# A change to a kernel

A Trainium2 kernel in raw Bass. Each change is traced through the code before it is run; then its result is given, and at the end why.

## The inputs

From the reference program:

~~~python
kernel_name = 'mk_prb_d1_jaxref_r4_fc8c6e'
_drawn_inputs = setup_inputs
def setup_inputs(seed: int=0):
    np.random.seed(seed)
    _w = jnp.asarray
    def _L0_attn_setup():
        import jax, jax.numpy as jnp
        import numpy as np
        H = 16
        D_IN = 512
        D_H = D_IN // H
        key = jax.random.key(seed)
        k1, k2, k3 = jax.random.split(key, 3)
        b, L = (2, 512)
        x = jax.random.normal(k1, (b, L, D_IN), dtype=jnp.float32)
        W_qkv = jax.random.normal(k2, (3 * D_IN, D_IN), dtype=jnp.float32) * D_IN ** (-0.5)
        W_o = jax.random.normal(k3, (D_IN, D_IN), dtype=jnp.float32) * D_IN ** (-0.5)
        return {'x': x, 'W_qkv': W_qkv, 'W_o': W_o}
    _L0_attn_in = _L0_attn_setup()
    def _L0_ffn_setup():
        import jax, jax.numpy as jnp
        import numpy as np
        EPS = 1e-06
        Q_B = 128.0
        def layer_norm(x):
            mean = jnp.mean(x, axis=-1, keepdims=True)
            var = jnp.var(x, axis=-1, keepdims=True)
            return (x - mean) / jnp.sqrt(var + EPS)
        def absmax_quant(x):
            gamma = jnp.max(jnp.abs(x), axis=-1, keepdims=True)
            x_hat = jnp.clip(x * Q_B / gamma, -Q_B + EPS, Q_B - EPS)
            return x_hat * gamma / Q_B
        def ternarize_weights(w):
            gamma = jnp.mean(jnp.abs(w))
            return jnp.sign(jnp.round(w / (gamma + EPS))) * gamma
        def bitlinear(x, w):
            xn = layer_norm(x)
            x_hat = xn + jax.lax.stop_gradient(absmax_quant(xn) - xn)
            w_hat = w + jax.lax.stop_gradient(ternarize_weights(w) - w)
            return jnp.einsum('bsd,od->bso', x_hat, w_hat)
        key = jax.random.key(seed)
        k1, k2, k3 = jax.random.split(key, 3)
        B, S, D = (4, 512, 512)
        x = jax.random.normal(k1, (B, S, D), dtype=jnp.float32)
        w_fc = jax.random.normal(k2, (4 * D, D), dtype=jnp.float32) / np.sqrt(D)
        w_proj = jax.random.normal(k3, (D, 4 * D), dtype=jnp.float32) / np.sqrt(4 * D)
        return {'x': x, 'w_fc': w_fc, 'w_proj': w_proj}
    _L0_ffn_in = _L0_ffn_setup()
    _d = {'L0_attn_x': _L0_attn_in['x'], 'L0_attn_W_qkv': _L0_attn_in['W_qkv'], 'L0_attn_W_o': _L0_attn_in['W_o'], 'L0_ffn_w_fc': _L0_ffn_in['w_fc'], 'L0_ffn_w_proj': _L0_ffn_in['w_proj']}
    _x0 = _d['L0_attn_x']
    _d['L0_attn_x'] = jax.random.normal(jax.random.fold_in(jax.random.key(seed), 1), (8, 1024, 512), dtype=_x0.dtype)
    del _x0
    return _d
def setup_inputs(seed=0):
    import zlib
    import numpy as np
    out = dict(_drawn_inputs(seed))
    spreads = {}
    factors = {}
    for name, (base, spread) in spreads.items():
        noise = np.random.default_rng([zlib.crc32(name.encode()), seed]).standard_normal(out[name].shape)
        drawn = base * np.exp(spread * noise) if base else spread * noise
        out[name] = jnp.asarray(drawn.astype(out[name].dtype))
    for name, factor in factors.items():
        out[name] = (out[name] * factor).astype(out[name].dtype)
    return out
~~~

## The kernel

This version passes the check below. Parts that the changes do not touch are left out, as marked.

~~~python
from contextlib import ExitStack
import concourse.bass as bass
from concourse import mybir
F32 = mybir.dt.float32
F32R = mybir.dt.float32r
F16 = mybir.dt.float16
ALU = mybir.AluOpType
ACT = mybir.ActivationFunctionType
AX = mybir.AxisListType
P = 128
B, L, D = 8, 1024, 512
H, DH = 16, 32
F = 4 * D
E3 = 3 * D
CD = D // P
CF = F // P
EPS_LN = 1e-5
EPS_BIT = 1e-6
TOP = 1024.0
BANK = 512
TT = 512
STEPS = B * L // TT
UNITS1 = CF // 2
THIRDS = E3 // BANK
HG = 4
GROUPS = B * H // HG
KT_N = L // P
UNITS = 2 * KT_N
STACK = 3 * DH
AUG = STACK + 2
HEAD = L * DH
POOLED = 6
def lin(g, k, c=0):
    if isinstance(g, int):
        return k * g + c
    r, a, o = g
    return r * (a * k) + (o * k + c)
def shift(g, d):
    return g + d if isinstance(g, int) else (g[0], g[1], g[2] + d)
def wait(eng, sem, value):
    if not isinstance(value, int) or value > 0:
        eng.wait_ge(sem, value)
def weight_stage(nc, W_qkv, W_o, w_fc, w_proj, keep):
    n_w = F * D
    with ExitStack() as ctx:
        sb = lambda name, shape, dt=F32: ctx.enter_context(nc.sbuf_tensor(name, shape, dt))
        sem = lambda name: ctx.enter_context(nc.semaphore(name))
# ... lines 48 to 56 left out
        part = sb("per_partition", [P, 4])
        total = sb("over_partitions", [P, 4])
        thr = sb("thresholds", [P, 6])
        ps = ctx.enter_context(nc.psum_tensor("weight_psum", [P, 4, BANK], F32))
        ps16 = ctx.enter_context(nc.psum_tensor("weight_psum16", [P, 3, 2 * BANK], F16))
        psw = ctx.enter_context(nc.psum_tensor("colsum_psum", [P, BANK], F32))
# ... lines 63 to 69 left out
        S = keep["scal"]
# ... lines 71 to 73 left out
        def _(sp):
            sp.dma_start(wqkv[:], W_qkv.rearrange("(j p) d -> p j d", p=P)).then_inc(ld["qkv"], 16)
            sp.dma_start(wfc[:], w_fc.rearrange("(j p) d -> p j d", p=P)).then_inc(ld["fc"], 16)
            sp.dma_start(wproj[:], w_proj.rearrange("(j p) f -> p j f", p=P)).then_inc(ld["proj"], 16)
            sp.dma_start(wo[:], W_o.rearrange("(j p) d -> p j d", p=P)).then_inc(ld["o"], 16)
        @block.gpsimd
        def _(pool):
            nc.gpsimd.memset(id32[:], 0.0)
            nc.gpsimd.memset(id16[:], 0.0).then_inc(ident, 1)
            pool.wait_ge(ident, 1)
            for m in (id32, id16):
                nc.gpsimd.affine_select(out=m[:], in_=m[:], compare_op=ALU.not_equal, fill=1.0, base=0,
                                        pattern=[[-1, P]], channel_multiplier=1).then_inc(ident, 1)
            for k, value in enumerate((-0.5, EPS_LN, EPS_BIT)):
                nc.gpsimd.memset(keep["powers"][:, 4 * k:4 * k + 4], value)
            nc.gpsimd.memset(ones16[:], 1.0)
            nc.gpsimd.memset(keep["ones32"][:], 1.0).then_inc(ident, 1)
            for k, op in enumerate((bass.bass_isa.ReduceOp.max, bass.bass_isa.ReduceOp.add, bass.bass_isa.ReduceOp.add)):
                pool.wait_ge(parts, k + 1)
                nc.gpsimd.partition_all_reduce(total[:, k:k + 1], part[:, k:k + 1], P, op).then_inc(reduced, 1)
# ... lines 94 to 139 left out
        def _(pe):
            pe.wait_ge(ident, 4)
            pe.wait_ge(ld["qkv"], 16)
            for u, (c, j) in enumerate(u32):
                wait(pe, free32, u - 3)
                for r in range(4):
                    last = nc.tensor.transpose(ps[:, u % 4, r * P:(r + 1) * P],
                                               wqkv[:, 4 * j + r, c * P:(c + 1) * P], id32[:])
                last.then_inc(full32, 1)
            def unit16(u, tiles):
                wait(pe, out16, u - 2)
                for r, tile in enumerate(tiles):
                    last = nc.tensor.transpose(ps16[:, u % 3, r * P:(r + 1) * P], tile, id16[:])
                last.then_inc(full16, 1)
            pe.wait_ge(tern, 1)
            for u in range(16):
                c, j = u % 4, u // 4
                unit16(u, [t1[:, 4 * j + r, c * P:(c + 1) * P] for r in range(4)])
            pe.wait_ge(tern, 2)
            for f in range(CF):
                unit16(16 + f, [t2[:, r, f * P:(f + 1) * P] for r in range(4)])
            pe.wait_ge(free32, len(u32))
            pe.wait_ge(ld["o"], 16)
            for c in range(CD):
                for r in range(4):
                    last = nc.tensor.transpose(ps[:, c, r * P:(r + 1) * P], wo[:, r, c * P:(c + 1) * P], id32[:])
                last.then_inc(wo_full, 1)
            pe.wait_ge(out16, 16 + CF)
            for f in range(CF):
                last = nc.tensor.matmul(psw[:], ones16[:], keep["t2T"][:, f, :], start=(f == 0), stop=(f == CF - 1))
            last.then_inc(cs_full, 1)
        @block.scalar
        def _(act):
            act.wait_ge(scaled, 1)
            for u, (c, j) in enumerate(u32):
                act.wait_ge(full32, u + 1)
                nc.scalar.activation(keep["wh"][:, c, j * BANK:(j + 1) * BANK], ps[:, u % 4, :], ACT.Copy,
                                     scale=S["scale"]).then_inc(hi_out, 1)
            for u in range(16):
                c, j = u % 4, u // 4
                act.wait_ge(full16, u + 1)
                nc.scalar.copy(keep["t1T"][:, c, j * 4 * P:(j + 1) * 4 * P], ps16[:, u % 3, 0:4 * P]).then_inc(out16, 1)
            for f in range(CF):
                act.wait_ge(full16, 16 + f + 1)
                nc.scalar.copy(keep["t2T"][:, f, :], ps16[:, (16 + f) % 3, 0:4 * P]).then_inc(out16, 1)
def token_stage(nc, x, qkv_dram, yx_dram, keep):
# ... lines 186 to 188 left out
    with ExitStack() as ctx:
        sb = lambda name, shape, dt=F32: ctx.enter_context(nc.sbuf_tensor(name, shape, dt))
        sem = lambda name: ctx.enter_context(nc.semaphore(name))
# ... lines 192 to 208 left out
        psA = ctx.enter_context(nc.psum_tensor("psA", [P, 4, BANK], F32))
        psB = ctx.enter_context(nc.psum_tensor("psB", [P, 2, BANK], F32))
        psC = ctx.enter_context(nc.psum_tensor("psC", [P, 2, BANK], F32))
# ... lines 212 to 222 left out
        S = keep["scal"]
        block = ctx.enter_context(nc.Block())
        last_adds = UNITS1 - 1
        PS = 9
        VS = 6
        def steps(eng, body):
            body(0, 0, True)
            body(1, 1, True)
            with eng.Fori(1, STEPS // 2 - 1) as n:
                body((n, 2, 0), 0, True)
                body((n, 2, 1), 1, True)
            body(STEPS - 2, 0, True)
            body(STEPS - 1, 1, False)
        def turn(t, k):
            return k * (t // 2) if isinstance(t, int) else t[0] * k + (t[2] // 2) * k
# ... lines 238 to 240 left out
        def _(sp):
            sp.dma_start(xs[:, 0], x_v[0]).then_inc(x_loaded[0], 16)
            def body(t, s, has_next):
                if has_next:
                    nxt = shift(t, 1)
                    wait(sp, y_stored[1 - s], turn(nxt, 16))
                    sp.dma_start(xs[:, 1 - s], x_v[at(nxt)]).then_inc(x_loaded[1 - s], 16)
                for i in range(4):
                    sp.wait_ge(b_out, lin(t, 12, 3 * i + 3))
                    sp.dma_start(qkv_v[at(t)][:, i, :], qkv[:, i % 2, :]).then_inc(qkv_stored[i % 2], 16)
                sp.wait_ge(y_ready, lin(t, 4, 4))
                sp.dma_start(yx_v[at(t)], xs[:, s]).then_inc(y_stored[s], 16)
            steps(sp, body)
            for k in range(2):
                sp.wait_ge(y_stored[k], 16 * STEPS // 2)
                sp.wait_ge(qkv_stored[k], 16 * STEPS * 2)
        @block.gpsimd
        def _(pool):
            def norm(t, s):
                k = [0]
                def link(ins):
                    k[0] += 1
                    ins.then_inc(pool_step, 1)
                    pool.wait_ge(pool_step, lin(t, PS, k[0]))
                var = mv[:, :, 1]
                v1, r1, a, v2, v2e, r2 = (sm[:, j, :] for j in range(6))
                pool.wait_ge(mv_ready, lin(t, 1, 1))
                link(nc.gpsimd.tensor_tensor(v1, var, keep["powers"][:, 4:8], ALU.add))
                link(nc.gpsimd.tensor_tensor(r1, v1, keep["powers"][:, 0:4], ALU.pow))
                link(nc.gpsimd.tensor_tensor(a, var, r1, ALU.mult))
                link(nc.gpsimd.tensor_tensor(v2, a, r1, ALU.mult))
                link(nc.gpsimd.tensor_tensor(v2e, v2, keep["powers"][:, 8:12], ALU.add))
                link(nc.gpsimd.tensor_tensor(r2, v2e, keep["powers"][:, 0:4], ALU.pow))
                link(nc.gpsimd.tensor_tensor(sm[:, 6, :], r1, r2, ALU.mult))
                link(nc.gpsimd.tensor_tensor(a, v2e, r2, ALU.mult))
                link(nc.gpsimd.tensor_tensor(rc[:, s, :], a, S["unscale"].to_broadcast([P, 4]), ALU.mult))
            def body(t, s, has_next):
                if has_next:
                    norm(shift(t, 1), 1 - s)
                for j in range(1, UNITS1):
                    pool.wait_ge(g_ready, lin(t, UNITS1, j + 1))
                    if j == 1:
                        wait(pool, st_full, lin(t, 1))
                    else:
                        pool.wait_ge(g_added, lin(t, last_adds, j - 1))
                    nc.gpsimd.tensor_tensor(gacc[:], g[:, 0, :] if j == 1 else gacc[:], g[:, j % 4, :],
                                            ALU.add).then_inc(g_added, 1)
                pool.wait_ge(var_ready, lin(t, 1, 1))
                nc.gpsimd.tensor_tensor(st[:, 5, :], st[:, 4, :], keep["powers"][:, 0:4], ALU.pow).then_inc(rs_ready, 1)
            norm(0, 0)
            steps(pool, body)
        @block.vector
        def _(dve):
# ... lines 294 to 324 left out
            def body(t, s, has_next):
# ... lines 326 to 362 left out
                for i in range(4):
# ... lines 364 to 371 left out
                    nc.vector.scalar_tensor_tensor(xs[:, s, i, :], cen[:], st[:, 7, i:i + 1], xs[:, s, i, :],
                                                   ALU.mult, ALU.add).then_inc(y_ready, 1)
            stats(0, 0)
            normed(0, 0)
            low(0, 0)
            steps(dve, body)
        @block.scalar
        def _(act):
            def high(t, s):
                for c in range(CD):
                    act.wait_ge(t_full, lin(t, 4, c + 1))
                    nc.scalar.copy(xh[:, s, c, :], psC[:, (1 - s + c) % 2, :]).then_inc(xh_ready, 1)
            def square(t, j):
                act.wait_ge(g_ready, lin(t, UNITS1, j + 1))
                if j >= 2:
                    act.wait_ge(sq_added, lin(t, last_adds, max(j - 2, 1)))
                else:
                    wait(act, sq_added, lin(t, last_adds))
                nc.scalar.activation(sq[:, j % 2, :], g[:, j % 4, :], ACT.Square).then_inc(sq_ready, 1)
            def body(t, s, has_next):
                for j in range(UNITS1):
                    act.wait_ge(a_full, lin(t, UNITS1, j + 1))
                    if j >= 4:
                        act.wait_ge(hl_ready, lin(t, UNITS1, j - 3))
                        act.wait_ge(g_added, lin(t, last_adds, max(j - 4, 1)))
                    else:
                        wait(act, hl_ready, lin(t, UNITS1, j - 3))
                        wait(act, g_added, lin(t, last_adds, j - 3))
                    nc.scalar.activation(g[:, j % 4, :], psA[:, 2 * (j % 2):2 * (j % 2) + 2, :], ACT.Gelu,
                                         scale=S["gamma1"]).then_inc(g_ready, 1)
                    if j:
                        square(t, j - 1)
                square(t, UNITS1 - 1)
                for u in range(12):
                    i, third = divmod(u, THIRDS)
                    if u == 6 and has_next:
                        high(shift(t, 1), 1 - s)
                    act.wait_ge(b_full, lin(t, 12, u + 1))
                    if third == 0:
                        wait(act, qkv_stored[i % 2], lin(t, 32, 16 * (i // 2)))
                    act.wait_ge(pool_step, lin(t, PS, PS))
                    nc.scalar.activation(qkv[:, i % 2, third * BANK:(third + 1) * BANK], psB[:, u % 2, :], ACT.Copy,
                                         scale=rc[:, s, i:i + 1]).then_inc(b_out, 1)
            high(0, 0)
            steps(act, body)
        @block.tensor
        def _(pe):
            def transposes(t, s, first=False):
                pe.wait_ge(x2_ready, lin(t, 1, 1))
                for c in range(CD):
# ... lines 422 to 476 left out
                    last.then_inc(y_full, 1)
            transposes(0, 0, first=True)
            steps(pe, body)
MISC = {0: [("T", 0, 0), ("T", 0, 1), ("T", 0, 2), ("T", 0, 3)], 1: [("D", 1, 1)],
        2: [("T", 1, 0), ("T", 1, 1)], 3: [("T", 1, 2), ("T", 1, 3)],
        5: [("T", 2, 0), ("T", 2, 1), ("A", 0)], 6: [("T", 2, 2), ("T", 2, 3)],
        7: [("T", 3, 0), ("T", 3, 1)], 8: [("T", 3, 2), ("T", 3, 3), ("A", 1)],
        10: [("D", 0, 0)], 11: [("A", 2)], 14: [("A", 3)]}
MAXIMA = [0] + [5] * 12 + [4] + [0] * 2
BUILD = {1: (1, 2), 4: (1, 3), 8: (2, 0), 10: (2, 1)}
def attention_stage(nc, qkv_dram, ot_dram, keep):
    per_head = 2 * KT_N
    scale = DH ** -0.5
    blocks = qkv_dram.rearrange("t e -> (t e)").rearrange("(m h p x) -> m p h x", h=HG, p=P, x=HEAD // P)
    with ExitStack() as ctx:
        sb = lambda name, shape, dt=F32: ctx.enter_context(nc.sbuf_tensor(name, shape, dt))
        sem = lambda name: ctx.enter_context(nc.semaphore(name))
        qn = sb("q_rows", [P, HG, KT_N, DH])
        kn = sb("k_rows", [P, HG, KT_N, DH])
        v = sb("v_rows", [P, 2, HG, KT_N, DH])
        qs = sb("q_stack", [P, 2, KT_N, 3, DH])
        ks = sb("k_stack", [P, 2, KT_N, 3, DH])
        qT = sb("q_stackT", [P, 2, HG, L], F32R)
        kT = sb("k_stackT", [P, 2, HG, L], F32R)
        pr = sb("probs", [P, 8, HG, BANK])
        acc = sb("probs_sum", [P, 2, HG, BANK])
        oraw = sb("out_raw", [P, 2, BANK])
        rden = sb("inverse_denominators", [P, BANK])
        on = sb("out_normed", [P, 2, BANK])
        mx = sb("half_maxima", [P, HG, KT_N, 2])
        nm = sb("negated_maxima", [P, 2, KT_N])
        au = sb("maxima_parts", [P, 2, 2, KT_N])
        rows = sb("maxima_rows", [2 * KT_N, 2, P])
        psX = ctx.enter_context(nc.psum_tensor("scores_for_maxima", [P, 2, BANK], F32))
        psS = ctx.enter_context(nc.psum_tensor("scores", [P, 2, 2, BANK], F32))
        psO = ctx.enter_context(nc.psum_tensor("outputs", [P, BANK], F32))
        psM = ctx.enter_context(nc.psum_tensor("misc", [P, BANK], F32))
        qk_loaded, v_loaded = sem("qk_loaded"), [sem("v_loaded0"), sem("v_loaded1")]
        ones_set = sem("ones_set")
        hi_ready, lo_ready = sem("hi_ready"), sem("lo_ready")
# ... lines 517 to 519 left out
        aug_loaded = [sem(f"maxima_loaded{h}") for h in range(HG)]
        s_full, exp_done, pv_done = sem("scores_full"), sem("exp_done"), sem("pv_done")
        added = sem("probs_added")
        d_full, d_out, oraw_out, on_ready = sem("den_full"), sem("den_out"), sem("out_raw_ready"), sem("out_normed_ready")
        ot_stored = [sem("ot_stored0"), sem("ot_stored1")]
        block = ctx.enter_context(nc.Block())
        def slot(g):
            return g % 2 if isinstance(g, int) else g[2] % 2
# ... lines 528 to 531 left out
        def groups(eng, body):
            body(-1, False, True)
            body(0, True, True)
            with eng.Fori(0, (GROUPS - 4) // 2) as m:
                body((m, 2, 1), True, True)
                body((m, 2, 2), True, True)
            body(GROUPS - 3, True, True)
            body(GROUPS - 2, True, True)
            body(GROUPS - 1, True, False)
        def builds(g, w, nxt):
            ahead, h = BUILD.get(w, (0, 0))
            last = isinstance(g, int) and g + ahead >= GROUPS
            return (shift(g, ahead), h) if ahead and nxt and not last else None
        def misc(g, w, cur, nxt):
            first = isinstance(g, int) and g <= 0
            return [e for e in MISC.get(w, [])
                    if (e[0] != "D" and nxt) or (e[0] == "D" and cur and not (e[1] and first))]
        def freed(g, e):
            if e[0] == "T":
                return t_out, lin(shift(g, 1), 4 * HG, 4 * e[1] + e[2] + 1)
            if e[0] == "A":
                return rows_ready, lin(shift(g, 1), HG, e[1] + 1)
            return d_out, lin(shift(g, -e[1]), 2, e[2] + 1)
        @block.sync
        def _(sp):
            def load_block(dst, g, section):
                group = at(g)
                return sp.dma_start(dst.rearrange("p h i d -> p h (i d)"), blocks[group + (group // 4) * 8 + 4 * section])
            def load_qk(g):
                wait(sp, lo_ready, lin(g, 2 * HG))
                load_block(qn[:], g, 0).then_inc(qk_loaded, 16)
                load_block(kn[:], g, 1).then_inc(qk_loaded, 16)
            def load_maxima(g, h):
                sp.wait_ge(rows_ready, lin(g, HG, h + 1))
                sp.dma_start(qT[STACK:AUG, slot(g), h, :].bitcast(F32).rearrange("a (i c) -> a i c", c=P),
                             rows[:, h % 2, :]).then_inc(aug_loaded[h], 16)
            def store_ot(g, hf):
                sp.wait_ge(on_ready, lin(g, 2, hf + 1))
                sp.dma_start(ot_dram[at(g)][hf], on[:, hf, :]).then_inc(ot_stored[hf], 16)
            def body(g, cur, nxt):
                n = shift(g, 1)
                if nxt:
                    wait(sp, pv_done, lin(g, UNITS))
                    load_block(v[:, slot(n)], n, 2).then_inc(v_loaded[slot(n)], 16)
                for w in range(UNITS):
                    for e in misc(g, w, cur, nxt):
                        if e[0] == "A":
                            load_maxima(n, e[1])
                        elif e[0] == "D":
                            store_ot(shift(g, -e[1]), e[2])
                    if w == 5 and nxt and not (isinstance(g, int) and g == GROUPS - 2):
                        load_qk(shift(g, 2))
            load_qk(0)
            groups(sp, body)
            store_ot(GROUPS - 1, 1)
            for hf in range(2):
                sp.wait_ge(ot_stored[hf], 16 * GROUPS)
        @block.gpsimd
        def _(pool):
            nc.gpsimd.memset(qT[96:P, :, :, :].bitcast(F32), 0.0)
            nc.gpsimd.memset(kT[96:P, :, :, :].bitcast(F32), 1.0).then_inc(ones_set, 1)
            def body(g, cur, nxt):
                if not cur:
                    return
                for hf in range(2):
                    wait(pool, d_full, lin(g, 2, hf - 1))
                    for j in range(1, POOLED):
                        pool.wait_ge(exp_done, lin(g, 2 * UNITS, 2 * (8 * hf + j) + 2))
                        if j > 1:
                            pool.wait_ge(added, lin(g, 2 * (POOLED - 1), (POOLED - 1) * hf + j - 1))
                        nc.gpsimd.tensor_tensor(acc[:, hf], pr[:, 0] if j == 1 else acc[:, hf], pr[:, j],
                                                ALU.add).then_inc(added, 1)
            groups(pool, body)
        @block.scalar
        def _(act):
            def build(g, h):
                act.wait_ge(qk_loaded, lin(g, 32, 32))
                wait(act, t_full, lin(g, 4 * HG, 4 * h - 4))
                for src, dst, step in ((kn, ks, 2), (qn, qs, 1)):
                    hi = dst[:, h % 2].bitcast(F32R)[:, :, 0:step + 1:step, :]
                    nc.scalar.copy(hi, src[:, h].unsqueeze(2).to_broadcast([P, KT_N, 2, DH])).then_inc(hi_ready, 1)
            def exp(g, w, hp):
                act.wait_ge(s_full, lin(g, 2 * UNITS, 2 * w + hp + 1))
                if hp == 0:
                    j, q = w % 8, w // 8 - 1
                    wait(act, pv_done, lin(g, UNITS, w - 7))
                    if j < POOLED:
                        wait(act, added, lin(g, 2 * (POOLED - 1), (POOLED - 1) * q + max(j, 1)))
                    else:
                        wait(act, d_full, lin(g, 2, q + 1))
                nc.scalar.activation(pr[:, w % 8, 2 * hp:2 * hp + 2, :], psS[:, hp], ACT.Exp,
                                     scale=scale).then_inc(exp_done, 1)
            def evacuate(g, h, q):
                act.wait_ge(t_full, lin(g, 4 * HG, 4 * h + q + 1))
                dst = (kT, qT)[q // 2]
                nc.scalar.copy(dst[0:STACK, slot(g), h, (q % 2) * BANK:(q % 2 + 1) * BANK],
                               psM[0:STACK, :]).then_inc(t_out, 1)
            def out_raw(g, hf):
                act.wait_ge(pv_done, lin(g, UNITS, 8 * hf + 8))
                wait(act, on_ready, lin(g, 2, hf - 1))
                nc.scalar.copy(oraw[:, hf, :], psO[:]).then_inc(oraw_out, 1)
            def body(g, cur, nxt):
                n = shift(g, 1)
                for w in range(UNITS):
                    stacks = [e for e in misc(g, w, cur, nxt) if e[0] == "T"]
                    if cur:
                        exp(g, w, 0)
                    for e in stacks[:1]:
                        evacuate(n, e[1], e[2])
                    if cur:
                        exp(g, w, 1)
                    for e in stacks[1:]:
                        evacuate(n, e[1], e[2])
                    if builds(g, w, nxt):
                        build(*builds(g, w, nxt))
                    if cur and w == 0 and not (isinstance(g, int) and g == 0):
                        out_raw(shift(g, -1), 1)
                    if cur and w == 8:
                        out_raw(g, 0)
            build(0, 0)
            build(0, 1)
            groups(act, body)
            out_raw(GROUPS - 1, 1)
        @block.vector
        def _(dve):
            def build(g, h):
                for k, (src, dst, hi, lo) in enumerate(((kn, ks, 0, 1), (qn, qs, 0, 2))):
                    dve.wait_ge(hi_ready, lin(g, 2 * HG, 2 * h + k + 1))
                    nc.vector.tensor_tensor(dst[:, h % 2].bitcast(F32R)[:, :, lo, :], src[:, h], dst[:, h % 2, :, hi, :],
                                            ALU.subtract).then_inc(lo_ready, 1)
            def maximum(g, r):
                dve.wait_ge(x_full, lin(g, per_head * HG, r + 1))
                h, t, kh = r // per_head, r % per_head // 2, r % 2
                nc.vector.tensor_reduce(mx[:, h, t, kh:kh + 1], psX[:, r % 2, :], axis=AX.X, op=ALU.max).then_inc(max_done, 1)
            def split_maxima(g, h):
                dve.wait_ge(max_done, lin(g, per_head * HG, per_head * (h + 1)))
                wait(dve, a_full, lin(g, HG, h - 1))
                nc.vector.tensor_reduce(nm[:, h % 2, :], mx[:, h], axis=AX.X, op=ALU.max, negate=True).then_inc(aug_step, 1)
                dve.wait_ge(aug_step, lin(g, 3 * HG, 3 * h + 1))
                nc.vector.tensor_copy(au[:, h % 2, 0, :].bitcast(F32R), nm[:, h % 2, :]).then_inc(aug_step, 1)
                dve.wait_ge(aug_step, lin(g, 3 * HG, 3 * h + 2))
                nc.vector.tensor_tensor(au[:, h % 2, 1, :].bitcast(F32R), nm[:, h % 2, :], au[:, h % 2, 0, :],
                                        ALU.subtract).then_inc(aug_step, 1)
            def copy_rows(g, h):
                dve.wait_ge(a_full, lin(g, HG, h + 1))
                wait(dve, aug_loaded[h % 2 + 2 * (1 - h // 2)], lin(g, 16, 16 * (h // 2)))
                nc.vector.tensor_copy(rows[:, h % 2, :], psM[0:2 * KT_N, 0:P]).then_inc(rows_ready, 1)
            def normalise(g, hf):
                dve.wait_ge(d_full, lin(g, 2, hf + 1))
                wait(dve, on_ready, lin(g, 2, hf))
                nc.vector.reciprocal(rden[:], psM[:]).then_inc(d_out, 1)
                dve.wait_ge(d_out, lin(g, 2, hf + 1))
                dve.wait_ge(oraw_out, lin(g, 2, hf + 1))
                wait(dve, ot_stored[hf], lin(g, 16))
                nc.vector.tensor_tensor(on[:, hf, :], oraw[:, hf, :], rden[:], ALU.mult).then_inc(on_ready, 1)
            def body(g, cur, nxt):
                n = shift(g, 1)
                r = 0
                for w in range(UNITS):
                    for k in range(MAXIMA[w] if nxt else 0):
                        maximum(n, r)
                        r += 1
                        if r % per_head == 0:
                            split_maxima(n, r // per_head - 1)
                    for e in misc(g, w, cur, nxt):
                        finish(g, e)
                    if builds(g, w, nxt):
                        build(*builds(g, w, nxt))
            def finish(g, e):
                if e[0] == "A":
                    copy_rows(shift(g, 1), e[1])
                elif e[0] == "D":
                    normalise(shift(g, -e[1]), e[2])
            build(0, 0)
            build(0, 1)
            groups(dve, body)
            normalise(GROUPS - 1, 1)
        @block.tensor
        def _(pe):
            def scores(g, w, hp):
                hf, i = divmod(w, KT_N)
                wait(pe, exp_done, lin(g, 2 * UNITS, 2 * w + hp - 1))
                if w == 0:
                    if hp == 0:
                        pe.wait_ge(t_out, lin(g, 4 * HG, 4 * HG))
                    for h in (2 * hp, 2 * hp + 1):
                        pe.wait_ge(aug_loaded[h], lin(g, 16, 16))
                for k in range(2):
                    h = 2 * hp + k
                    last = nc.tensor.matmul(psS[:, hp, k, :], kT[0:AUG, slot(g), h, i * P:(i + 1) * P],
                                            qT[0:AUG, slot(g), h, hf * BANK:(hf + 1) * BANK], start=True, stop=True)
                last.then_inc(s_full, 1)
            def outputs(g, w, pair):
                hf, i = divmod(w, KT_N)
                if pair == 0:
                    pe.wait_ge(exp_done, lin(g, 2 * UNITS, 2 * w + 2))
                    if w == 0:
                        pe.wait_ge(v_loaded[slot(g)], turn(g, 16) + 16)
                    if i == 0:
                        wait(pe, oraw_out, lin(g, 2, hf))
                for h in (2 * pair, 2 * pair + 1):
                    last = nc.tensor.matmul(psO[32 * h:32 * h + 32, :], v[:, slot(g), h, i, :], pr[:, w % 8, h, :],
                                            start=(i == 0), stop=(i == KT_N - 1))
                if pair == 1:
                    last.then_inc(pv_done, 1)
            def max_scores(g, r):
                h, t, kh = r // per_head, r % per_head // 2, r % 2
                if r % per_head == 0:
                    pe.wait_ge(t_out, lin(g, 4 * HG, 4 * h + 4))
                wait(pe, max_done, lin(g, per_head * HG, r - 1))
                nc.tensor.matmul(psX[:, r % 2, :], qT[0:STACK, slot(g), h, t * P:(t + 1) * P],
                                 kT[0:STACK, slot(g), h, kh * BANK:(kh + 1) * BANK], start=True, stop=True).then_inc(x_full, 1)
            def transposes(g, h, q):
                pe.wait_ge(lo_ready, lin(g, 2 * HG, 2 * h + q // 2 + 1))
                src = (ks, qs)[q // 2][:, h % 2].rearrange("p i r d -> p i (r d)")
                for k in range(4):
                    last = nc.tensor.transpose(psM[0:STACK, k * P:(k + 1) * P], src[:, 4 * (q % 2) + k, :], keep["id32"][:])
                last.then_inc(t_full, 1)
            def maxima_rows(g, h):
                pe.wait_ge(aug_step, lin(g, 3 * HG, 3 * h + 3))
                nc.tensor.transpose(psM[0:2 * KT_N, 0:P], au[:, h % 2].rearrange("p a i -> p (a i)"),
                                    keep["id32"][:]).then_inc(a_full, 1)
            den_parts = KT_N - POOLED + 1
            def denominators(g, hf, k):
                if k == 0:
                    pe.wait_ge(exp_done, lin(g, 2 * UNITS, UNITS * (hf + 1)))
                part = pr[:, POOLED + k] if k < den_parts - 1 else acc[:, hf]
                if k == den_parts - 1:
                    pe.wait_ge(added, lin(g, 2 * (POOLED - 1), (POOLED - 1) * (hf + 1)))
                for h in range(HG):
                    last = nc.tensor.matmul(psM[32 * h:32 * h + 32, :], keep["ones32"][:, 0:32], part[:, h, :],
                                            start=(k == 0), stop=(k == den_parts - 1))
                if k == den_parts - 1:
                    last.then_inc(d_full, 1)
            def entry(g, e, before):
                if before:
                    wait(pe, *before)
                if e[0] == "T":
                    transposes(shift(g, 1), e[1], e[2])
                elif e[0] == "A":
                    maxima_rows(shift(g, 1), e[1])
                else:
                    denominators(shift(g, -e[1]), e[2], 0)
                return freed(g, e)
            def body(g, cur, nxt):
                n = shift(g, 1)
                first = isinstance(g, int) and g == 0
                before = None if isinstance(g, int) and g < 0 else freed(shift(g, -1), ("A", 3))
                for w in range(UNITS):
                    entries = misc(g, w, cur, nxt)
                    prev = (g, w - 1) if w else (shift(g, -1), UNITS - 1)
                    begin, todo = sum(MAXIMA[:w]), MAXIMA[w] if nxt else 0
                    for k in range(4):
                        if cur and k < 2:
                            scores(g, w, k)
                        if cur and k >= 2 and (w or not first):
                            outputs(*prev, k - 2)
                        if k < len(entries):
                            before = entry(g, entries[k], before)
                        for r in range(begin + todo * k // 4, begin + todo * (k + 1) // 4):
                            max_scores(n, r)
                        if entries and entries[0][0] == "D" and 1 <= k < den_parts:
                            denominators(shift(g, -entries[0][1]), entries[0][2], k)
            pe.wait_ge(ones_set, 1)
            groups(pe, body)
            for pair in range(2):
                outputs(GROUPS - 1, UNITS - 1, pair)
            wait(pe, *freed(GROUPS - 1, ("D", 0, 0)))
            for k in range(den_parts):
                denominators(GROUPS - 1, 1, k)
def output_stage(nc, ot_dram, yx_dram, out, keep):
    ot_v = ot_dram.rearrange("(b g) f p q -> b f p g q", g=HG)
    yx_v = yx_dram.rearrange("(b p f i) d -> b f p i d", p=P, f=2, i=4)
    out_v = out.rearrange("b (p f i) d -> b f p i d", p=P, f=2, i=4)
    with ExitStack() as ctx:
        sb = lambda name, shape, dt=F32: ctx.enter_context(nc.sbuf_tensor(name, shape, dt))
        sem = lambda name: ctx.enter_context(nc.semaphore(name))
        ot = sb("attention_out", [P, 2, HG, BANK])
        y = sb("x_plus_ffn", [P, 2, 4, D])
        ps = ctx.enter_context(nc.psum_tensor("projected", [P, 4, BANK], F32))
# ... lines 812 to 817 left out
        def _(sp):
            def load(b, f, k):
                sp.dma_start(ot[:, f], ot_v[b][f]).then_inc(loaded[f], 16)
                sp.dma_start(y[:, f], yx_v[b][f]).then_inc(y_loaded[f], 16)
            load(0, 0, 0)
            load(0, 1, 0)
            with sp.Fori(1, B) as b:
                for f in range(2):
                    sp.wait_ge(summed, b * 8 + (4 * f - 4))
                    sp.dma_start(out_v[b - 1][f], y[:, f]).then_inc(stored[f], 16)
                    sp.dma_start(ot[:, f], ot_v[b][f]).then_inc(loaded[f], 16)
                    sp.wait_ge(stored[f], b * 16)
                    sp.dma_start(y[:, f], yx_v[b][f]).then_inc(y_loaded[f], 16)
            for f in range(2):
                sp.wait_ge(summed, 8 * B - 4 + 4 * f)
                sp.dma_start(out_v[B - 1][f], y[:, f]).then_inc(stored[f], 16)
            for f in range(2):
                sp.wait_ge(stored[f], 16 * B)
        @block.tensor
        def _(pe):
            def body(b):
                for f in range(2):
                    pe.wait_ge(loaded[f], lin(b, 16, 16))
                    for i in range(4):
                        wait(pe, summed, lin(b, 8, 4 * f + i - 3))
                        for c in range(CD):
                            last = nc.tensor.matmul(ps[:, i, :], ot[:, f, c, i * P:(i + 1) * P], keep["woT"][:, c, :],
                                                    start=(c == 0), stop=(c == CD - 1))
                        last.then_inc(full, 1)
            body(0)
            with pe.Fori(1, B) as b:
                body((b, 1, 0))
        @block.vector
        def _(dve):
            with dve.Fori(0, B) as b:
                for f in range(2):
                    dve.wait_ge(y_loaded[f], b * 16 + 16)
                    for i in range(4):
                        dve.wait_ge(full, b * 8 + (4 * f + i + 1))
                        nc.vector.tensor_tensor(y[:, f, i, :], ps[:, i, :], y[:, f, i, :], ALU.add).then_inc(summed, 1)
def build(nc, x, W_qkv, W_o, w_fc, w_proj, out):
    qkv_dram = nc.dram_tensor("qkv_scratch", (B * L, E3), F32).ap()
    yx_dram = nc.dram_tensor("x_plus_ffn_scratch", (B * L, D), F32).ap()
    ot_dram = nc.dram_tensor("attention_scratch", (GROUPS, 2, P, BANK), F32).ap()
    with ExitStack() as ctx:
        sb = lambda name, shape, dt=F32: ctx.enter_context(nc.sbuf_tensor(name, shape, dt))
        keep = {
            "id32": sb("id32", [P, P]), "ones32": sb("ones32", [P, 32]), "powers": sb("powers_and_epsilons", [P, 12]),
            "woT": sb("woT", [P, CD, D]),
        }
        scalars = sb("scalars", [P, 8])
        names = ("scale", "unscale", "gamma1", "gamma2", "inv1", "ninv1", "gamma12")
        keep["scal"] = {k: scalars[:, j:j + 1] for j, k in enumerate(names)}
        with ExitStack() as weights:
            wsb = lambda name, shape, dt: weights.enter_context(nc.sbuf_tensor(name, shape, dt))
            keep["wh"] = wsb("wqkvT_hi", [P, CD, E3], F16)
            keep["wl"] = wsb("wqkvT_lo", [P, CD, E3], F16)
            keep["t1T"] = wsb("ternary_fcT", [P, CD, F], F16)
            keep["t2T"] = wsb("ternary_projT", [P, CF, D], F16)
            keep["colsum"] = wsb("ternary_proj_sums", [P, D], F32)
            weight_stage(nc, W_qkv, W_o, w_fc, w_proj, keep)
            token_stage(nc, x.rearrange("b l d -> (b l) d"), qkv_dram, yx_dram, keep)
        attention_stage(nc, qkv_dram, ot_dram, keep)
        output_stage(nc, ot_dram, yx_dram, out, keep)
_INS = ["L0_attn_x", "L0_attn_W_qkv", "L0_attn_W_o", "L0_ffn_w_fc", "L0_ffn_w_proj"]
def kernel(**inputs):
# ... lines 884 to 888 left out
    for name in _INS:
        a = np.ascontiguousarray(inputs[name])
        arrays[f"in_{name}"] = a
        args.append(nc.dram_tensor(f"in_{name}", a.shape, mybir.dt.from_np(a.dtype), kind="ExternalInput").ap())
    out = nc.dram_tensor("out_0", (B, L, D), F32, kind="ExternalOutput").ap()
# ... lines 894 to 897 left out
~~~

## The check

Each version is built for the chip and then run in the instruction-level simulator with its race detector on. The run must end, and the outputs must be finite and agree with the reference within bounds. A version can fail by a data race, a semaphore race, a deadlock, NaN or inf, wrong values, a read of memory that it has not written, or a refusal by the build. The simulator fills memory that was never written with NaN and refuses most reads of bytes that still belong to an earlier tile.

## Change 1, to the kernel above

~~~diff
--- before.py
+++ after.py
@@ -477,13 +477,16 @@
                     last.then_inc(y_full, 1)
             transposes(0, 0, first=True)
             steps(pe, body)
-MISC = {0: [("T", 0, 0), ("T", 0, 1), ("T", 0, 2), ("T", 0, 3)], 1: [("D", 1, 1)],
-        2: [("T", 1, 0), ("T", 1, 1)], 3: [("T", 1, 2), ("T", 1, 3)],
-        5: [("T", 2, 0), ("T", 2, 1), ("A", 0)], 6: [("T", 2, 2), ("T", 2, 3)],
-        7: [("T", 3, 0), ("T", 3, 1)], 8: [("T", 3, 2), ("T", 3, 3), ("A", 1)],
-        10: [("D", 0, 0)], 11: [("A", 2)], 14: [("A", 3)]}
+DEN_STEPS = KT_N - POOLED + 1
+MISC = {0: {0: ("D", 1, 1), 3: ("T", 0, 0), 4: ("T", 0, 1), 5: ("T", 0, 2)}, 1: {0: ("T", 0, 3)},
+        2: {0: ("T", 1, 0), 1: ("T", 1, 1)}, 3: {0: ("T", 1, 2), 1: ("T", 1, 3)},
+        5: {0: ("T", 2, 0), 1: ("T", 2, 1), 3: ("A", 0)}, 6: {0: ("T", 2, 2), 1: ("T", 2, 3)},
+        7: {0: ("T", 3, 0), 1: ("T", 3, 1)}, 8: {0: ("T", 3, 2), 1: ("T", 3, 3), 3: ("A", 1)},
+        10: {0: ("D", 0, 0)}, 11: {3: ("A", 2)}, 14: {3: ("A", 3)}}
 MAXIMA = [0] + [5] * 12 + [4] + [0] * 2
 BUILD = {1: (1, 2), 4: (1, 3), 8: (2, 0), 10: (2, 1)}
+INVERT = {0: (1, 1, (0, 1)), 1: (1, 1, (2,)), 2: (1, 1, (3,)),
+          13: (0, 0, (0,)), 14: (0, 0, (1, 2)), 15: (0, 0, (3,))}
 def attention_stage(nc, qkv_dram, ot_dram, keep):
     per_head = 2 * KT_N
     scale = DH ** -0.5
@@ -501,7 +504,8 @@
         pr = sb("probs", [P, 8, HG, BANK])
         acc = sb("probs_sum", [P, 2, HG, BANK])
         oraw = sb("out_raw", [P, 2, BANK])
-        rden = sb("inverse_denominators", [P, BANK])
+        den = sb("denominators", [P, BANK])
+        rden = sb("inverse_denominators", [P, 2, BANK])
         on = sb("out_normed", [P, 2, BANK])
         mx = sb("half_maxima", [P, HG, KT_N, 2])
         nm = sb("negated_maxima", [P, 2, KT_N])
@@ -520,6 +524,7 @@
         aug_loaded = [sem(f"maxima_loaded{h}") for h in range(HG)]
         s_full, exp_done, pv_done = sem("scores_full"), sem("exp_done"), sem("pv_done")
         added = sem("probs_added")
+        inverted = sem("inverted")
         d_full, d_out, oraw_out, on_ready = sem("den_full"), sem("den_out"), sem("out_raw_ready"), sem("out_normed_ready")
         ot_stored = [sem("ot_stored0"), sem("ot_stored1")]
         block = ctx.enter_context(nc.Block())
@@ -542,10 +547,11 @@
             ahead, h = BUILD.get(w, (0, 0))
             last = isinstance(g, int) and g + ahead >= GROUPS
             return (shift(g, ahead), h) if ahead and nxt and not last else None
+        def has_half(g, cur, back):
+            return cur and not (back and isinstance(g, int) and g == 0)
         def misc(g, w, cur, nxt):
-            first = isinstance(g, int) and g <= 0
-            return [e for e in MISC.get(w, [])
-                    if (e[0] != "D" and nxt) or (e[0] == "D" and cur and not (e[1] and first))]
+            return {k: e for k, e in MISC.get(w, {}).items()
+                    if (nxt if e[0] != "D" else has_half(g, cur, e[1]))}
         def freed(g, e):
             if e[0] == "T":
                 return t_out, lin(shift(g, 1), 4 * HG, 4 * e[1] + e[2] + 1)
@@ -574,11 +580,12 @@
                     wait(sp, pv_done, lin(g, UNITS))
                     load_block(v[:, slot(n)], n, 2).then_inc(v_loaded[slot(n)], 16)
                 for w in range(UNITS):
-                    for e in misc(g, w, cur, nxt):
+                    for e in misc(g, w, cur, nxt).values():
                         if e[0] == "A":
                             load_maxima(n, e[1])
-                        elif e[0] == "D":
-                            store_ot(shift(g, -e[1]), e[2])
+                    for back, hf, quarters in [INVERT[w]] if w in INVERT else []:
+                        if quarters[-1] == 3 and has_half(g, cur, back):
+                            store_ot(shift(g, -back), hf)
                     if w == 5 and nxt and not (isinstance(g, int) and g == GROUPS - 2):
                         load_qk(shift(g, 2))
             load_qk(0)
@@ -588,20 +595,37 @@
                 sp.wait_ge(ot_stored[hf], 16 * GROUPS)
         @block.gpsimd
         def _(pool):
-            nc.gpsimd.memset(qT[96:P, :, :, :].bitcast(F32), 0.0)
-            nc.gpsimd.memset(kT[96:P, :, :, :].bitcast(F32), 1.0).then_inc(ones_set, 1)
+            def build(g, h):
+                for k, (src, dst, hi, lo) in enumerate(((kn, ks, 0, 1), (qn, qs, 0, 2))):
+                    pool.wait_ge(hi_ready, lin(g, 2 * HG, 2 * h + k + 1))
+                    nc.gpsimd.tensor_tensor(dst[:, h % 2].bitcast(F32R)[:, :, lo, :], src[:, h], dst[:, h % 2, :, hi, :],
+                                            ALU.subtract).then_inc(lo_ready, 1)
+            def add(g, hf, j):
+                if j == 1:
+                    wait(pool, d_full, lin(g, 2, hf - 1))
+                pool.wait_ge(exp_done, lin(g, 2 * UNITS, 2 * (8 * hf + j) + 2))
+                if j > 1:
+                    pool.wait_ge(added, lin(g, 2 * (POOLED - 1), (POOLED - 1) * hf + j - 1))
+                nc.gpsimd.tensor_tensor(acc[:, hf], pr[:, 0] if j == 1 else acc[:, hf], pr[:, j],
+                                        ALU.add).then_inc(added, 1)
+            def normalise(g, hf):
+                pool.wait_ge(inverted, lin(g, 8, 4 * hf + 4))
+                pool.wait_ge(oraw_out, lin(g, 2, hf + 1))
+                wait(pool, ot_stored[hf], lin(g, 16))
+                nc.gpsimd.tensor_tensor(on[:, hf, :], oraw[:, hf, :], rden[:, hf, :], ALU.mult).then_inc(on_ready, 1)
             def body(g, cur, nxt):
-                if not cur:
-                    return
-                for hf in range(2):
-                    wait(pool, d_full, lin(g, 2, hf - 1))
-                    for j in range(1, POOLED):
-                        pool.wait_ge(exp_done, lin(g, 2 * UNITS, 2 * (8 * hf + j) + 2))
-                        if j > 1:
-                            pool.wait_ge(added, lin(g, 2 * (POOLED - 1), (POOLED - 1) * hf + j - 1))
-                        nc.gpsimd.tensor_tensor(acc[:, hf], pr[:, 0] if j == 1 else acc[:, hf], pr[:, j],
-                                                ALU.add).then_inc(added, 1)
+                for w in range(UNITS):
+                    if cur and 1 <= w % 8 < POOLED:
+                        add(g, w // 8, w % 8)
+                    if builds(g, w, nxt):
+                        build(*builds(g, w, nxt))
+                    for back, hf, quarters in [INVERT[w]] if w in INVERT else []:
+                        if quarters[-1] == 3 and has_half(g, cur, back):
+                            normalise(shift(g, -back), hf)
+            build(0, 0)
+            build(0, 1)
             groups(pool, body)
+            normalise(GROUPS - 1, 1)
         @block.scalar
         def _(act):
             def build(g, h):
@@ -630,18 +654,25 @@
                 act.wait_ge(pv_done, lin(g, UNITS, 8 * hf + 8))
                 wait(act, on_ready, lin(g, 2, hf - 1))
                 nc.scalar.copy(oraw[:, hf, :], psO[:]).then_inc(oraw_out, 1)
+            def denominators(g, hf):
+                act.wait_ge(d_full, lin(g, 2, hf + 1))
+                wait(act, inverted, lin(g, 8, 4 * hf))
+                nc.scalar.copy(den[:], psM[:]).then_inc(d_out, 1)
             def body(g, cur, nxt):
                 n = shift(g, 1)
                 for w in range(UNITS):
-                    stacks = [e for e in misc(g, w, cur, nxt) if e[0] == "T"]
+                    entries = misc(g, w, cur, nxt)
                     if cur:
                         exp(g, w, 0)
-                    for e in stacks[:1]:
-                        evacuate(n, e[1], e[2])
+                    if 0 in entries and entries[0][0] == "T":
+                        evacuate(n, entries[0][1], entries[0][2])
                     if cur:
                         exp(g, w, 1)
-                    for e in stacks[1:]:
-                        evacuate(n, e[1], e[2])
+                    for k, e in entries.items():
+                        if e[0] == "T" and k:
+                            evacuate(n, e[1], e[2])
+                        elif e[0] == "D":
+                            denominators(shift(g, -e[1]), e[2])
                     if builds(g, w, nxt):
                         build(*builds(g, w, nxt))
                     if cur and w == 0 and not (isinstance(g, int) and g == 0):
@@ -652,13 +683,9 @@
             build(0, 1)
             groups(act, body)
             out_raw(GROUPS - 1, 1)
+            denominators(GROUPS - 1, 1)
         @block.vector
         def _(dve):
-            def build(g, h):
-                for k, (src, dst, hi, lo) in enumerate(((kn, ks, 0, 1), (qn, qs, 0, 2))):
-                    dve.wait_ge(hi_ready, lin(g, 2 * HG, 2 * h + k + 1))
-                    nc.vector.tensor_tensor(dst[:, h % 2].bitcast(F32R)[:, :, lo, :], src[:, h], dst[:, h % 2, :, hi, :],
-                                            ALU.subtract).then_inc(lo_ready, 1)
             def maximum(g, r):
                 dve.wait_ge(x_full, lin(g, per_head * HG, r + 1))
                 h, t, kh = r // per_head, r % per_head // 2, r % 2
@@ -676,14 +703,13 @@
                 dve.wait_ge(a_full, lin(g, HG, h + 1))
                 wait(dve, aug_loaded[h % 2 + 2 * (1 - h // 2)], lin(g, 16, 16 * (h // 2)))
                 nc.vector.tensor_copy(rows[:, h % 2, :], psM[0:2 * KT_N, 0:P]).then_inc(rows_ready, 1)
-            def normalise(g, hf):
-                dve.wait_ge(d_full, lin(g, 2, hf + 1))
-                wait(dve, on_ready, lin(g, 2, hf))
-                nc.vector.reciprocal(rden[:], psM[:]).then_inc(d_out, 1)
-                dve.wait_ge(d_out, lin(g, 2, hf + 1))
-                dve.wait_ge(oraw_out, lin(g, 2, hf + 1))
-                wait(dve, ot_stored[hf], lin(g, 16))
-                nc.vector.tensor_tensor(on[:, hf, :], oraw[:, hf, :], rden[:], ALU.mult).then_inc(on_ready, 1)
+            def invert(g, hf, quarters):
+                if quarters[0] == 0:
+                    dve.wait_ge(d_out, lin(g, 2, hf + 1))
+                    wait(dve, on_ready, lin(g, 2, hf - 1))
+                for q in quarters:
+                    cols = slice(q * P, (q + 1) * P)
+                    nc.vector.reciprocal(rden[:, hf, cols], den[:, cols]).then_inc(inverted, 1)
             def body(g, cur, nxt):
                 n = shift(g, 1)
                 r = 0
@@ -693,19 +719,15 @@
                         r += 1
                         if r % per_head == 0:
                             split_maxima(n, r // per_head - 1)
-                    for e in misc(g, w, cur, nxt):
-                        finish(g, e)
-                    if builds(g, w, nxt):
-                        build(*builds(g, w, nxt))
-            def finish(g, e):
-                if e[0] == "A":
-                    copy_rows(shift(g, 1), e[1])
-                elif e[0] == "D":
-                    normalise(shift(g, -e[1]), e[2])
-            build(0, 0)
-            build(0, 1)
+                    for e in misc(g, w, cur, nxt).values():
+                        if e[0] == "A":
+                            copy_rows(n, e[1])
+                    for back, hf, quarters in [INVERT[w]] if w in INVERT else []:
+                        if has_half(g, cur, back):
+                            invert(shift(g, -back), hf, quarters)
+            nc.vector.memset(kT[STACK:AUG, :, :, :].bitcast(F32), 1.0).then_inc(ones_set, 1)
             groups(dve, body)
-            normalise(GROUPS - 1, 1)
+            invert(GROUPS - 1, 1, range(4))
         @block.tensor
         def _(pe):
             def scores(g, w, hp):
@@ -751,17 +773,16 @@
                 pe.wait_ge(aug_step, lin(g, 3 * HG, 3 * h + 3))
                 nc.tensor.transpose(psM[0:2 * KT_N, 0:P], au[:, h % 2].rearrange("p a i -> p (a i)"),
                                     keep["id32"][:]).then_inc(a_full, 1)
-            den_parts = KT_N - POOLED + 1
             def denominators(g, hf, k):
                 if k == 0:
                     pe.wait_ge(exp_done, lin(g, 2 * UNITS, UNITS * (hf + 1)))
-                part = pr[:, POOLED + k] if k < den_parts - 1 else acc[:, hf]
-                if k == den_parts - 1:
+                part = pr[:, POOLED + k] if k < DEN_STEPS - 1 else acc[:, hf]
+                if k == DEN_STEPS - 1:
                     pe.wait_ge(added, lin(g, 2 * (POOLED - 1), (POOLED - 1) * (hf + 1)))
                 for h in range(HG):
                     last = nc.tensor.matmul(psM[32 * h:32 * h + 32, :], keep["ones32"][:, 0:32], part[:, h, :],
-                                            start=(k == 0), stop=(k == den_parts - 1))
-                if k == den_parts - 1:
+                                            start=(k == 0), stop=(k == DEN_STEPS - 1))
+                if k == DEN_STEPS - 1:
                     last.then_inc(d_full, 1)
             def entry(g, e, before):
                 if before:
@@ -781,23 +802,23 @@
                     entries = misc(g, w, cur, nxt)
                     prev = (g, w - 1) if w else (shift(g, -1), UNITS - 1)
                     begin, todo = sum(MAXIMA[:w]), MAXIMA[w] if nxt else 0
-                    for k in range(4):
+                    for k in range(6):
                         if cur and k < 2:
                             scores(g, w, k)
-                        if cur and k >= 2 and (w or not first):
+                        if cur and 2 <= k < 4 and (w or not first):
                             outputs(*prev, k - 2)
-                        if k < len(entries):
+                        if k in entries:
                             before = entry(g, entries[k], before)
-                        for r in range(begin + todo * k // 4, begin + todo * (k + 1) // 4):
+                        elif 0 in entries and entries[0][0] == "D" and k < DEN_STEPS:
+                            denominators(shift(g, -entries[0][1]), entries[0][2], k)
+                        for r in range(begin + todo * k // 4, begin + min(todo * (k + 1) // 4, todo)):
                             max_scores(n, r)
-                        if entries and entries[0][0] == "D" and 1 <= k < den_parts:
-                            denominators(shift(g, -entries[0][1]), entries[0][2], k)
             pe.wait_ge(ones_set, 1)
             groups(pe, body)
             for pair in range(2):
                 outputs(GROUPS - 1, UNITS - 1, pair)
             wait(pe, *freed(GROUPS - 1, ("D", 0, 0)))
-            for k in range(den_parts):
+            for k in range(DEN_STEPS):
                 denominators(GROUPS - 1, 1, k)
 def output_stage(nc, ot_dram, yx_dram, out, keep):
     ot_v = ot_dram.rearrange("(b g) f p q -> b f p g q", g=HG)
~~~

### Trace

**Step 1. Hunks in order.**
- `MISC` becomes a dict of dicts keyed by PE slot k 0..5. D(1,1) moves from w=1 to w=0, T(0,0..2) to w=0 slots 3..5, T(0,3) to w=1. `DEN_STEPS` and `INVERT` are new.
- SBUF: `den` [P,512] is new; `rden` becomes [P,2,512].
- New semaphore `inverted`.
- `has_half` is new; `misc` returns a dict.
- SP: `store_ot` moves to w=2 and w=15.
- Pool: gains `build` (low parts, `lo_ready`), `add` spread over units, and `normalise` (`on_ready`). The memsets leave.
- ACT: new `denominators` copies `psM` to `den` and increments `d_out`.
- DVE: loses `build` and `normalise`, gains `invert` in quarters and a memset of `kT[STACK:AUG]`.
- PE: six slots per unit.

**Step 2. Memsets.** Before, qT and kT partitions 96..127 were filled; now only kT 96..97. Does anything read qT 96..97 unwritten, or rows 98 and up? `scores` reads `[0:AUG]`, which is 0..97. qT rows 96..97 come from `load_maxima` (`qT[STACK:AUG, ...]`), and `scores` at w=0 waits `aug_loaded[h]` at 16g+16. `max_scores` reads only `[0:STACK]`. DVE increments `ones_set` once, and PE waits for 1 before its first instruction. ACT's evacuations write kT rows 0..95, disjoint from the memset.

**Step 3. Space.** qn, kn 8192; v 8192; qs, ks 12288; qT, kT 65536; pr 65536; acc 16384; oraw 4096; den 2048; rden 4096; on 4096; mx, nm, au, rows 1472. The sum is 191936. `keep` adds 512+128+48+8192+32 = 8912, giving 200848 bytes. The Trainium skill's SBUF page gives about 208 KiB usable, so about 12,000 bytes remain. No PSUM tensor is added.

**Step 4. Legality.** Pool's new operands are kn, ks, qn, qs, oraw, rden and on, all SBUF; the Trainium skill bars GpSimd from PSUM, and `psM` is read by ACT into `den` first. `build` writes an F32R view from Pool. Nothing printed bars it, and the skill has no rule on that dtype there. Values survive either rounding: the transposes read `ks` as F32 and ACT writes the F32R qT/kT afterwards. DVE's reciprocal reads and writes SBUF F32.

**Step 5. Low parts on Pool.** Can Pool overwrite a stack slot PE still reads? ACT's hi copy waits `t_full` at 16g+4h-4, all transposes through head h-2, and Pool waits `hi_ready` at 8g+2h+k+1. `lo_ready` has one incrementer. Counts: build(0,0) and build(0,1) give 4; body(-1) w=1 and w=4 give 8; w=8 and w=10 give 12 for group 1. Pool's body no longer returns early when `cur` is false, so those calls run. `load_qk(1)` at SP w=5 waits 8: satisfied.

**Step 6. PE slots and psM, body(g), middle trip.** w=0: k=0 waits `rows_ready` 4g+4 and starts D(g-1,1); k=1,2 take the `elif`, since `k < DEN_STEPS` = 3; step 2 increments `d_full` to 2g. Slot 3 runs T(0,0) after `d_out` 2g, which ACT posts when its `psM` copy completes. Slots 4 and 5 each wait for the previous `t_out`. So no two engines meet in the bank and no transpose lands inside the three-step accumulation. w=10 runs D(g,0) after `rows_ready` for A1, and w=11 slot 3 runs A2 after `d_out` 2g+1. In body(-1) D is filtered and `before` is None; in body(0) D(1,1) is filtered by `has_half`.

**Step 7. Maxima ranges with six slots.** For todo=5, k=0..3 give 0-1, 1-2, 2-3, 3-5. k=4 gives start 5, end min(6,5)=5; k=5 gives start 6, end 5. Both are empty. For 4: one each, then empty. The total stays 64. r=0 falls at w=1 k=0 and needs `t_out` 16n+4, including T(0,3). That transpose is issued just before it, and ACT evacuates it between `exp(g,1,0)` and `exp(g,1,1)`; `scores(g,1,0)` is already issued. No cycle. Heads 1, 2, 3 start at w=4, 7, 10, with their transposes at w≤3, 6, 8.

**Step 8. ACT w=0.** exp, exp, then `denominators(g-1,1)` waits `d_full` 2g. PE reaches that after outputs pair 0 of (g-1,15) and `added` 10g, whose last add is Pool's w=13 of g-1. It also waits `inverted` 8(g-1)+4, DVE's w=15 of g-1. Then come three evacuations and `out_raw`, whose `pv_done` is issued at PE slot 3 before T(0,0). PE w=1 outputs need `oraw_out` 2g, supplied there.

**Step 9. den, rden, oraw, on.** Does ACT overwrite `den` early? For (g,0) it waits `inverted` 8g, all quarters of (g-1,1). `invert(g,0)` waits `on_ready` 2g-1, normalise(g-1,0); `invert(g,1)` waits 2g, normalise(g-1,1). Both free the same `rden` half. In the first loop trip g-1=0 gives register value 0, not negative. Later quarters follow the waiting one on DVE. `normalise` waits `inverted` 8g+4hf+4, `oraw_out` 2g+hf+1 and `ot_stored[hf]` 16g. `out_raw` waits `on_ready` 2g+hf-1, the earlier reader of that half. Single incrementers: ACT `d_out`, DVE `inverted`, Pool `on_ready`.

**Step 10. Queue cycles through Pool and SP.** Pool w=2 waits for DVE w=2, which needs PE w=2. PE needs no Pool work from w≥2 until T(3,0) at w=7 (build at Pool w=4). Pool w=15 waits for DVE w=15, behind copy_rows(n,3) at w=14, which needs `aug_loaded[1]` from SP w=8. SP at w=15 waits for Pool, having already issued A3's load at w=14. ACT in the next group at w=0..5 needs only adds of the previous group, done by Pool w=13. At w=6 it needs `d_full` 2g (PE w=0), and at w=14 it needs 2g+1 (PE w=10). DVE w=0 waits for ACT w=0 alone; PE's first max_scores comes later. No loop closes.

**Step 11. A entries in slot 3.** A0 at w=5 needs `aug_step` 3 from r=15, in w=4, and T(2,1)'s `t_out`. DVE's copy_rows follows maxima 20..24, which PE issues in w=5 before T(2,2) waits at w=6. A1, A2, A3 need r=31 (w=7), 47 (w=10), 63 (w=13), all earlier.

**Step 12. acc and pr.** `add` j=1 waits `d_full` 2g+hf-1, the last reader of that half. Slots 6 and 7 of `pr` are freed by `d_full` and `pv_done`, and slots 0..5 by `added` and `pv_done`, as the exp waits state.

**Step 13. Tail.** In body(127) `nxt` is false; D(1,1) and D(0,0) run. PE then waits `d_out` 2·127+1 and runs three steps. ACT copies, DVE inverts `range(4)`, reaching `inverted` 1024, Pool normalises to `on_ready` 256, and SP stores. Totals match `16 * GROUPS`.

**Step 14. Weighing.** No fault was found. The riskiest new access is ACT's read of `psM` at w=0 with three transposes close behind it; `freed` returning `d_out` for D, waited on by slot 3, closes it. What stays open is an F32R output on Pool, which no printed line forbids. The forecast is that the version passes.

Verdict before the run: it passes the check (chance of passing: 87 in 100).

### Result

The version passed the check.

## Why change 1 passed

A near version failed with a data race:

~~~text
RaceCondition: Serialization hazard (Pool instruction with Q7 core 0 writing SBUF partitions 96-111 then Pool instruction with Q7 core 6 writing SBUF partitions 96-111): the earlier instruction is Pool instruction #293 and engine Pool is only synchronized with Pool instructions through #291 when the current instruction issues; two Q7 cores both reading, or both writing, the same 16 SBUF partitions at the same time can corrupt data and hang the Pool engine (seen on trn2 hardware). Make the Pool engine wait for the earlier instruction's completion before it issues the current one.
Earlier instruction:
[cut]
~~~

From that version to this one:

~~~diff
--- before.py
+++ after.py
@@ -596,6 +596,4 @@
         @block.gpsimd
         def _(pool):
-            nc.gpsimd.memset(qT[96:P, :, :, :].bitcast(F32), 0.0)
-            nc.gpsimd.memset(kT[96:P, :, :, :].bitcast(F32), 1.0).then_inc(ones_set, 1)
             def build(g, h):
                 for k, (src, dst, hi, lo) in enumerate(((kn, ks, 0, 1), (qn, qs, 0, 2))):
@@ -728,4 +726,5 @@
                         if has_half(g, cur, back):
                             invert(shift(g, -back), hf, quarters)
+            nc.vector.memset(kT[STACK:AUG, :, :, :].bitcast(F32), 1.0).then_inc(ones_set, 1)
             groups(dve, body)
             invert(GROUPS - 1, 1, range(4))
~~~

The easiest place to break was Pool's start-up. The near version kept `memset(qT[96:P...])` and `memset(kT[96:P...])` on Pool, then ran `build(0, 0)`. A memset starting at partition 96 has Q7 core 0 writing 96-111. The `tensor_tensor` in `build` starts at partition 0, so core 6 writes 96-111. Its only wait is `hi_ready`, raised by ACT copies that never waited for the memsets. The message reports this overlap: #293 is likely the kT memset, and the later instruction likely the first subtraction. The byte ranges need not overlap, since `ks` and `kT` are different tensors.

The deciding rule is the message's: two cores writing the same 16 partitions need a wait for the earlier instruction's completion. The Trainium skill's GPSIMD page supports it, saying consecutive Pool instructions are no barrier between cores.

The passing version fills `kT[STACK:AUG]` on DVE, so Pool's printed instructions in this stage all start at partition 0. Rows 98 and up are not read, and qT rows 96-97 come from `load_maxima`.

The starting kernel had the same memsets, but its first Pool add waited on `exp_done`. That follows `scores`, which PE issues only after `pe.wait_ge(ones_set, 1)`. Putting `build` on Pool bypassed that chain.

The trace in hindsight. The forecast was right, but no step examined which Q7 core serves a partition. Step 2 followed the memset's rows and `ones_set`, not Pool's core map, and Step 14 named ACT's `psM` read as riskiest.

False steps:
- Step 13: "body(127)", "2·127+1", "`inverted` 1024" and "`on_ready` 256". `GROUPS` is 8·16/4 = 32, so these are body(31), 63, 256 and 64.
- Step 10: "DVE w=0 waits for ACT w=0 alone". `invert(g-1, 1)` also waits `on_ready` 2g-2, raised by Pool's `normalise(g-2, 1)` at w=2 of the previous body. No cycle follows.
- Step 10: "ACT in the next group at w=0..5 needs only adds of the previous group". That holds for the exps' direct waits on Pool, but `out_raw(g-1, 1)` at w=0 also waits `on_ready` 2g-2, raised by the same `normalise(g-2, 1)`. No cycle follows here either.

The result settles Step 4's doubt about an F32R output on Pool for the build and simulator; on a chip it is not run.

To carry over. When work is moved onto Pool next to an instruction that starts at another partition, work out which Q7 core serves each 16 partitions in both. Check that a wait reaching the earlier one's completion stands between them, even when the tensors differ.
